# A change to a kernel

A Trainium2 kernel in Tile for eight cores. Each change is traced through the code before it is run; then its result is given, and at the end why.

## The inputs

From the reference program:

~~~python
kernel_name = 'mk_audio_tower_d1_tok_audfeat2048_r4_d5baf7'
~~~

The reference program's inputs, by name, type and shape, before any split over the cores:

~~~text
x: bfloat16 [8, 750, 320]
L0_tok_ln_pre_g: bfloat16 [640]
L0_tok_ln_pre_b: bfloat16 [640]
L0_tok_router_w: bfloat16 [8, 640]
L0_tok_router_b: bfloat16 [8]
L0_tok_shared_w12: bfloat16 [256, 640]
L0_tok_shared_w3: bfloat16 [512, 128]
L0_tok_experts_w12: bfloat16 [8, 256, 640]
L0_tok_experts_w3: bfloat16 [8, 512, 128]
L0_tok_ln_post_g: bfloat16 [512]
L0_tok_ln_post_b: bfloat16 [512]
L0_attn_Wq: bfloat16 [2048, 512]
L0_attn_bq: bfloat16 [2048]
L0_attn_Wk: bfloat16 [512, 512]
L0_attn_bk: bfloat16 [512]
L0_attn_Wv: bfloat16 [512, 512]
L0_attn_bv: bfloat16 [512]
L0_attn_Wo: bfloat16 [512, 2048]
L0_ffn_gate_w: bfloat16 [8, 512]
L0_ffn_w_gate: bfloat16 [8, 512, 352]
L0_ffn_w_up: bfloat16 [8, 512, 352]
L0_ffn_w_down: bfloat16 [8, 352, 512]
L0_ffn_shgate_w: bfloat16 [512]
L0_ffn_shw_gate: bfloat16 [512, 704]
L0_ffn_shw_up: bfloat16 [512, 704]
L0_ffn_shw_down: bfloat16 [704, 512]
~~~

## The kernel

This version passes the check below.

~~~python
from concourse import libnrt, mybir
import concourse.bass as bass
from concourse.masks import make_identity
BF = mybir.dt.bfloat16
F32 = mybir.dt.float32
F16 = mybir.dt.float16
ACT = mybir.ActivationFunctionType
ALU = mybir.AluOpType
AX = mybir.AxisListType
T = 375
NT = [128, 128, 119]
E = 8
HF = 352
HS = 704
CAP = 128
REG = 384
NS = E * REG
EP = 2
PC = E - EP
ND = EP * REG
def input_shard_spec():
    return {"x": (("core_a", "core_b", "hbm"), None, None)}
def kernel(tc, ins, outs):
    nc = tc.nc
    out = outs[0]
    x = ins["x"]
    with tc.sbuf_pool(name="w", bufs=1) as wp, tc.sbuf_pool(name="c", bufs=1) as cp, \
            tc.sbuf_pool(name="s", bufs=2) as sp, tc.psum_pool(name="ps", bufs=1) as psp, \
            tc.tile_pool(name="dram", bufs=1, space=bass.MemoryType.DRAM) as dp:
        def bank(tag, bufs, shape, dt):
            t = psp.tile([128, 512 if dt == F32 else 1024], dt, name=tag, tag=tag, bufs=bufs)
            f = 1
            for v in shape[1:]:
                f *= v
            t = t[0:shape[0], 0:f]
            return t.rearrange("p (a b) -> p a b", a=shape[1]) if len(shape) == 3 else t
        def mm(shape, dt=F32):
            return bank("mm", 4, shape, dt)
        def acct(shape, dt=F32):
            return bank("acc", 3, shape, dt)
        def sm(shape, dt=F32):
            return bank("sm", 1, shape, dt)
        aw = tc.alloc_tile_pool(name="aw", bufs=1)
        tp = tc.alloc_tile_pool(name="tok", bufs=1)
        def after(inst, dep):
            tc.add_manual_dep(inst.ins, dep.ins.name, mybir.DependencyInfo(mybir.DependencyClass.Sync, mybir.DependencyReason.DATA),
                              reason="order")
        def order(inst, dep):
            tc.add_manual_dep(inst.ins, dep.ins.name, mybir.DependencyInfo(mybir.DependencyClass.NoSync, mybir.DependencyReason.SCHED_ONLY),
                              reason="order")
        pid = nc.partition_id()
        idb = cp.tile([128, 128], BF, name="idb")
        make_identity(nc, idb[:])
        idh = cp.tile([128, 128], F16, name="idh")
        make_identity(nc, idh[:])
        mhalf = cp.tile([128, 1], F32, name="mhalf")
        nc.vector.memset(mhalf[:], -0.5)
        ones = cp.tile([128, 128], BF, name="ones")
        nc.vector.memset(ones[:], 1.0)
        dum = cp.tile([128, 1], F32, name="dum")
        nc.scalar.activation(out=dum[:], in_=mhalf[:], func=ACT.Silu)
        pwm = bank("sm", 1, [128, 512], F32)
        def warm_up(c, w, dep=None):
            for v in range(c):
                m_ = (nc.tensor.matmul(pwm[:, 0:w * 128], lhsT=ones[:], rhs=ones[:].unsqueeze(1).to_broadcast([128, w, 128]), start=True, stop=True))
                if dep is not None and v == 0:
                    after(m_, dep)
        warm_up(12, 4)
        xt = tp.tile([128, 3, 640], BF, name="xt")
        xr = x[0].rearrange("(t two) d -> t (two d)", two=2)
        nc.sync.dma_start(out=xt[:, 0, :], in_=xr[0:128, :])
        nc.sync.dma_start(out=xt[:, 1, :], in_=xr[128:256, :])
        nc.gpsimd.dma_start(out=xt[0:119, 2, :], in_=xr[256:375, :])
        nc.gpsimd.dma_start(out=xt[119:128, 2, :], in_=xr[0:9, :])
        rows = cp.tile([10, 128], BF, name="rows")
        rowb = cp.tile([16, 128], BF, name="rowb")
        rw = cp.tile([8, 640], BF, name="rw")
        rb_bc = cp.tile([128, 8], BF, name="rb_bc")
        gw = cp.tile([9, 512], BF, name="gw")
        pg = cp.tile([128, 512], BF, name="pg")
        pb = cp.tile([128, 512], BF, name="pb")
        bk = cp.tile([128, 512], BF, name="bk")
        bvb = cp.tile([128, 512], BF, name="bvb")
        nc.scalar.dma_start(out=rows[0:5, :], in_=ins["L0_tok_ln_pre_g"].rearrange("(k p) -> k p", p=128))
        nc.scalar.dma_start(out=rows[5:10, :], in_=ins["L0_tok_ln_pre_b"].rearrange("(k p) -> k p", p=128))
        nc.scalar.dma_start(out=rw[:], in_=ins["L0_tok_router_w"][:, :])
        w12T = tp.tile([128, 5, 9 * 256], BF, name="w12T")
        w3T = tp.tile([128, 1, 9 * 512], BF, name="w3T")
        wkT = aw.tile([128, 4, 512], BF, name="wkT", tag="wkT")
        wvT = aw.tile([128, 4, 512], BF, name="wvT", tag="wvT")
        wqT = aw.tile([128, 4, 2048], BF, name="wqT", tag="wqT")
        woT = aw.tile([128, 16, 512], BF, name="woT", tag="woT")
        wgf = wp.tile([128, 4 * E * HF + 32], BF, name="wg")
        wuf = wp.tile([128, 4 * E * HF + 32], BF, name="wu")
        nc.vector.memset(wgf[:, 4 * E * HF:], 0.0)
        nc.vector.memset(wuf[:, 4 * E * HF:], 0.0)
        wg = wgf[:, 0:4 * E * HF].rearrange("p (k e h) -> p k e h", k=4, e=E)
        wu = wuf[:, 0:4 * E * HF].rearrange("p (k e h) -> p k e h", k=4, e=E)
        swg = wp.tile([128, 4, 768], BF, name="swg")
        swu = wp.tile([128, 4, 640], BF, name="swu")
        swd = wp.tile([128, 6, 512], BF, name="swd")
        nc.sync.dma_start_transpose(out=w12T[:, :, 2048:2304], in_=ins["L0_tok_shared_w12"][:, :])
        xT = tp.tile([128, 5, 384], BF, name="xT", tag="xa")
        nc.sync.dma_start_transpose(out=xT[:, :, 0:256], in_=xr[0:256, :])
        nc.sync.dma_start(out=rb_bc[:], in_=ins["L0_tok_router_b"][:].partition_broadcast(128))
        w12f = ins["L0_tok_experts_w12"].rearrange("e r d -> (e r) d")
        for e in range(0, E, 2):
            nc.sync.dma_start_transpose(out=w12T[:, :, e * 256:(e + 2) * 256], in_=w12f[e * 256:(e + 2) * 256, :])
        nc.sync.dma_start_transpose(out=w3T[:, :, 4096:4608], in_=ins["L0_tok_shared_w3"][:, :])
        nc.sync.dma_start_transpose(out=w3T[:, :, 0:4096], in_=ins["L0_tok_experts_w3"].rearrange("e o h -> (e o) h"))
        for t_, n_ in ((pg, "L0_tok_ln_post_g"), (pb, "L0_tok_ln_post_b")):
            nc.sync.dma_start(out=t_[:], in_=ins[n_][:].partition_broadcast(128))
        nc.sync.dma_start(out=bk[:], in_=ins["L0_attn_bk"][:].partition_broadcast(128))
        nc.sync.dma_start(out=bvb[:], in_=ins["L0_attn_bv"][:].partition_broadcast(128))
        nc.sync.dma_start(out=rowb[:], in_=ins["L0_attn_bq"].rearrange("(k p) -> k p", p=128))
        nc.sync.dma_start(out=gw[0:8, :], in_=ins["L0_ffn_gate_w"][:, :])
        nc.sync.dma_start(out=gw[8:9, :], in_=ins["L0_ffn_shgate_w"][:].unsqueeze(0))
        nc.sync.dma_start_transpose(out=wkT[:], in_=ins["L0_attn_Wk"][:, :])
        nc.sync.dma_start_transpose(out=wvT[:], in_=ins["L0_attn_Wv"][:, :])
        nc.sync.dma_start_transpose(out=wqT[:], in_=ins["L0_attn_Wq"][:, :])
        nc.sync.dma_start_transpose(out=woT[:], in_=ins["L0_attn_Wo"][:, :])
        upr = ins["L0_ffn_shw_up"].rearrange("(k p) h -> p k h", p=128)
        nc.sync.dma_start(out=swg[:, :, 0:704], in_=ins["L0_ffn_shw_gate"].rearrange("(k p) h -> p k h", p=128))
        nc.sync.dma_start(out=swg[:, :, 704:768], in_=upr[:, :, 640:704])
        nc.sync.dma_start(out=swu[:], in_=upr[:, :, 0:640])
        nc.sync.dma_start(out=swd[:, 0:5, :], in_=ins["L0_ffn_shw_down"][0:640, :].rearrange("(k p) h -> p k h", p=128))
        nc.sync.dma_start(out=swd[64:128, 5, :], in_=ins["L0_ffn_shw_down"][640:704, :])
        def load_gu(v):
            k = v // 2
            wt, nm = ((wg, "L0_ffn_w_gate"), (wu, "L0_ffn_w_up"))[v % 2]
            return nc.sync.dma_start(out=wt[:, k, :, :], in_=ins[nm][:, k * 128:(k + 1) * 128, :].rearrange("e p h -> p e h"))
        last_stat = [None, None]
        def stats(src_chunks, n, eps, dep=None):
            st = sp.tile([128, len(src_chunks), 6], F32, name="st", bufs=3)
            for c, a in enumerate(src_chunks):
                bs = nc.vector.bn_stats(out=st[:n, c, :], in_=a)
                if dep is not None:
                    after(bs, dep)
            mv = sp.tile([128, 2], F32, name="mv", bufs=3)
            nc.vector.bn_aggr(out=mv[:n, :], in_=st[:n])
            rs = sp.tile([128, 1], F32, name="rs", bufs=3)
            last_stat[0] = nc.vector.tensor_scalar_add(rs[:n], mv[:n, 1:2], eps)
            last_stat[1] = nc.gpsimd.tensor_tensor(out=rs[:n], in0=rs[:n], in1=mhalf[:n], op=ALU.pow)
            return mv, rs
        def normalize(dst, src, mv, rs, n):
            return nc.vector.tensor_scalar(out=dst, in0=src, scalar1=mv[:n, 0:1], scalar2=rs[:n, 0:1],
                                           op0=ALU.subtract, op1=ALU.mult)
        def normalize_act(dst, src, mv, rs, n):
            nm = sp.tile([128, 1], F32, name="nm", bufs=3)
            nc.gpsimd.tensor_scalar(out=nm[:n], in0=mv[:n, 0:1], scalar1=rs[:n, 0:1], scalar2=-1.0, op0=ALU.mult, op1=ALU.mult)
            nc.scalar.activation(out=dst, in_=src, func=ACT.Identity, scale=rs[:n, 0:1], bias=nm[:n, 0:1])
        colv = cp.tile([128, 10], F32, name="colv")
        bq1 = cp.tile([128, 16], F32, name="bq1")
        nbq = cp.tile([128, 16], F32, name="nbq")
        bqc = cp.tile([128, 16], F32, name="bqc")
        rwT = cp.tile([128, 5, 8], BF, name="rwT")
        gwT = cp.tile([128, 4, 9], BF, name="gwT")
        nxT = tp.tile([128, 5, 384], F16, name="nxT")
        n16 = cp.tile([128, 3, 640], F16, name="n16", tag="hn")
        combT = cp.tile([16, 384], F16, name="combT")
        ln = cp.tile([128, 3, 512], F16, name="ln")
        sel = cp.tile([16, 8, 128], BF, name="sel")
        c1 = cp.tile([128, 8], F32, name="c1")
        c0 = cp.tile([128, 8], F32, name="c0")
        prs = cp.tile([128, 4, 32], F32, name="prs")
        mvs, rss = [], []
        def pre_ln(i, dep=None):
            mv, rs = stats([xt[:, i, 0:320], xt[:, i, 320:640]], 128, 1e-6, dep)
            mvs.append(mv)
            rss.append(rs)
            return normalize(n16[:, i, :], xt[:, i, :], mv, rs, 128)
        pre_ln(0)
        norm1 = pre_ln(1)
        tri = cp.tile([128, 128], BF, name="tri")
        nc.gpsimd.affine_select(out=tri[:], in_=ones[:], compare_op=ALU.is_gt, fill=0.0, base=0,
                                pattern=[[1, 128]], channel_multiplier=-1)
        iota8 = cp.tile([128, 8], F32, name="iota8")
        nc.gpsimd.iota(iota8[:], pattern=[[1, 8]], base=0, channel_multiplier=0, allow_small_or_imprecise_dtypes=True)
        xg = dp.tile([NS, 512], F16, name="xg")
        yd = dp.tile([ND, 512], BF, name="yd")
        wt = dp.tile([NS, 2], F32, name="wt")
        p = mm([128, 10], BF)
        nc.tensor.transpose(p[:], rows[:], idb[0:10, 0:10])
        nc.scalar.copy(colv[:], p[:])
        p = mm([128, 5, 8], BF)
        for k in range(5):
            nc.tensor.transpose(p[:, k, :], rw[:, k * 128:(k + 1) * 128], idb[0:8, 0:8])
        nc.scalar.copy(rwT[:], p[:])
        rgb = cp.tile([128, 2, 5, 8], F32, name="rgb")
        rg = cp.tile([128, 5, 32], BF, name="rg")
        for v in range(2):
            nc.gpsimd.tensor_tensor(out=rgb[:, v], in0=rwT[:], in1=colv[:, v * 5:v * 5 + 5].unsqueeze(2).to_broadcast([128, 5, 8]), op=ALU.mult)
            nc.gpsimd.tensor_copy(rg[:, :, v * 16:v * 16 + 8], rgb[:, v])
            last_rg = nc.gpsimd.tensor_tensor(out=rg[:, :, v * 16 + 8:v * 16 + 16], in0=rgb[:, v], in1=rg[:, :, v * 16:v * 16 + 8], op=ALU.subtract)
        id2 = cp.tile([16, 8], BF, name="id2")
        after(nc.gpsimd.tensor_tensor(out=id2[:], in0=idb[0:16, 0:8], in1=idb[0:16, 8:16], op=ALU.add), last_rg)
        nc.gpsimd.tensor_copy(sel[:], id2[:].unsqueeze(2).to_broadcast([16, 8, 128]))
        def pre_T(k, i0, i1):
            p = (acct if k < 3 else mm)([128, (i1 - i0) * 128], F16)
            for i in range(i0, i1):
                nc.tensor.transpose(p[:, (i - i0) * 128:(i - i0 + 1) * 128], n16[:, i, k * 128:(k + 1) * 128], idh[:])
            dst = nxT[:, k, i0 * 128:i1 * 128]
            if k % 2 == 1:
                return nc.scalar.activation(out=dst, in_=p[:], func=ACT.Identity, scale=colv[:, k:k + 1], bias=colv[:, 5 + k:6 + k])
            else:
                return nc.vector.tensor_scalar(out=dst, in0=p[:], scalar1=colv[:, k:k + 1], scalar2=colv[:, 5 + k:6 + k],
                                        op0=ALU.mult, op1=ALU.add)
        evs = [pre_T(k, 0, 2) for k in range(5)]
        warm_up(6, 1, norm1)
        pre_ln(2, evs[4])
        actT = tp.tile([128, 9, 384], F16, name="actT", tag="xa")
        eorder = [8] + list(range(8))
        gmm = [None]
        def tok_gu(es, t0, w):
            c = len(es) * w
            g = mm([128, c])
            u = mm([128, c])
            for dst, off in ((g, 0), (u, 128)):
                for v, e in enumerate(es):
                    for k in range(5):
                        gmm[0] = nc.tensor.matmul(dst[:, v * w:(v + 1) * w], lhsT=w12T[:, k, e * 256 + off:e * 256 + off + 128],
                                         rhs=nxT[:, k, t0:t0 + w], start=k == 0, stop=k == 4)
            s = sp.tile([128, 512], F32, name="st_", bufs=2)
            lsilu = nc.scalar.activation(out=s[:, 0:c], in_=g[:], func=ACT.Silu)
            if es[0] < 8:
                cb = acct([128, c])
                for v, e in enumerate(es):
                    nc.tensor.matmul(cb[:, v * w:(v + 1) * w], lhsT=sel[:, e, :], rhs=combT[:, t0:t0 + w], start=True, stop=True)
                nc.vector.tensor_mul(s[:, 0:c], s[:, 0:c], cb[:])
            nc.vector.tensor_mul(actT[:, es[0]:es[0] + len(es), t0:t0 + w], s[:, 0:c].rearrange("p (e t) -> p e t", t=w),
                                 u[:].rearrange("p (e t) -> p e t", t=w))
            return lsilu
        lmm = tok_gu([8], 0, 256)
        p = mm([128, 5, 128], BF)
        for k in range(5):
            nc.tensor.transpose(p[:, k, :], xt[:, 2, k * 128:(k + 1) * 128], idb[:])
        nc.vector.tensor_copy(xT[:, :, 256:384], p[:])
        pr = sm([128, 4, 32])
        for i in range(4):
            for k in range(5):
                rm = nc.tensor.matmul(pr[:, i, :], lhsT=xT[:, k, i * 128:(i + 1) * 128] if i < 3 else ones[:], rhs=rg[:, k, :], start=k == 0, stop=k == 4)
                if i == 0 and k == 0:
                    after(rm, lmm)
        lg = cp.tile([128, 3, 8], F32, name="lg")
        mx = cp.tile([128, 3, 8], F32, name="mx")
        ex = cp.tile([128, 3, 8], F32, name="ex")
        mk = cp.tile([128, 3, 8], F32, name="mk")
        z = cp.tile([128, 3], F32, name="z")
        d = cp.tile([128, 3], F32, name="d")
        comb = cp.tile([128, 3, 16], F16, name="comb")
        nc.vector.tensor_copy(prs[:], pr[:])
        nc.vector.tensor_add(lg[:], prs[:, 0:3, 0:8], prs[:, 0:3, 8:16])
        nc.vector.scalar_tensor_tensor(out=c1[:], in0=prs[:, 3, 0:8], scalar=-1.0, in1=prs[:, 3, 8:16], op0=ALU.mult, op1=ALU.subtract)
        nc.vector.tensor_add(c0[:], prs[:, 3, 16:24], prs[:, 3, 24:32])
        nc.vector.tensor_add(c0[:], c0[:], rb_bc[:])
        for i in range(3):
            nc.vector.scalar_tensor_tensor(out=lg[:, i, :], in0=c1[:], scalar=mvs[i][:, 0:1], in1=lg[:, i, :], op0=ALU.mult, op1=ALU.add)
            nc.vector.scalar_tensor_tensor(out=lg[:, i, :], in0=lg[:, i, :], scalar=rss[i][:, 0:1], in1=c0[:], op0=ALU.mult, op1=ALU.add)
        for i in range(3):
            nc.vector.max(out=mx[:, i, :], in_=lg[:, i, :])
        nc.vector.tensor_sub(ex[:], lg[:], mx[:, :, 0:1].to_broadcast([128, 3, 8]))
        nc.scalar.activation(out=ex[:], in_=ex[:], func=ACT.Tanh, scale=0.5)
        et = cp.tile([128, 3, 8], F32, name="et")
        nc.vector.tensor_scalar(out=et[:], in0=ex[:], scalar1=-1.0, scalar2=1.0, op0=ALU.mult, op1=ALU.add)
        nc.vector.reciprocal(et[:], et[:])
        nc.vector.scalar_tensor_tensor(out=ex[:], in0=ex[:], scalar=1.0, in1=et[:], op0=ALU.add, op1=ALU.mult)
        nc.vector.tensor_tensor(out=mk[:], in0=lg[:], in1=mx[:, :, 1:2].to_broadcast([128, 3, 8]), op=ALU.is_ge)
        nc.vector.tensor_reduce(out=z[:], in_=ex[:], axis=AX.X, op=ALU.add)
        nc.vector.tensor_mul(ex[:], ex[:], mk[:])
        nc.vector.tensor_reduce(out=d[:], in_=ex[:], axis=AX.X, op=ALU.add)
        nc.vector.scalar_tensor_tensor(out=d[:], in0=z[:], scalar=1e-20, in1=d[:], op0=ALU.mult, op1=ALU.add)
        nc.vector.reciprocal(d[:], d[:])
        nc.vector.tensor_mul(ex[:], ex[:], d[:].unsqueeze(2).to_broadcast([128, 3, 8]))
        nc.vector.tensor_copy(comb[:, :, 0:8], ex[:])
        nc.vector.tensor_sub(comb[:, :, 8:16], ex[:], comb[:, :, 0:8])
        pc = sm([16, 384], F16)
        for i in range(3):
            nc.tensor.transpose(pc[:, i * 128:(i + 1) * 128], comb[:, i, :], idh[:])
        nc.vector.tensor_copy(combT[:], pc[:])
        for e in range(0, 8, 2):
            tok_gu([e, e + 1], 0, 256)
            if e == 4:
                for k in range(5):
                    pre_T(k, 2, 3)
        tiles = list(range(3))
        lT = cp.tile([128, 4, 384], F16, name="lT")
        sk = cp.tile([128, 3, 512], BF, name="sk")
        va = cp.tile([128, 3, 4, 130], BF, name="va")
        nc.gpsimd.memset(va[:, :, :, 128:130], 1.0)
        h = cp.tile([128, 3, 512], F32, name="h", tag="hn")
        chain = []
        def w3_stage(i):
            n = 128
            acc = acct([128, 512])
            for q, e in enumerate(eorder):
                nc.tensor.matmul(acc[:n, :], lhsT=actT[:, e, i * 128:i * 128 + n], rhs=w3T[:, 0, e * 512:(e + 1) * 512],
                                 start=q == 0, stop=q == 8)
            mv, rs = stats([acc[:n, :]], n, 1e-6)
            nc.vector.scalar_tensor_tensor(out=h[:n, i, :], in0=acc[:n, :], scalar=mv[:n, 0:1], in1=pg[:n, :],
                                           op0=ALU.subtract, op1=ALU.mult)
            nc.vector.scalar_tensor_tensor(out=h[:n, i, :], in0=h[:n, i, :], scalar=rs[:n, 0:1], in1=pb[:n, :],
                                           op0=ALU.mult, op1=ALU.add)
            mv, rs = stats([h[:n, i, :]], n, 1e-5)
            if i == 2:
                chain.append(last_stat[0])
                chain.append(normalize(ln[:n, i, :], h[:n, i, :], mv, rs, n))
                chain.append(last_stat[1])
            else:
                normalize_act(ln[:n, i, :], h[:n, i, :], mv, rs, n)
        def kv_T(i):
            p = mm([128, 4, 128], F16)
            for k in range(4):
                nc.tensor.transpose(p[:, k, :], ln[:, i, k * 128:(k + 1) * 128], idh[:])
            nc.scalar.copy(lT[:, :, i * 128:(i + 1) * 128], p[:])
        def kv_stage(i):
            pk = mm([128, 512])
            pv = mm([128, 512])
            if i < 2:
                nc.tensor.matmul(pk[:], lhsT=ones[0:1, :], rhs=bk[0:1, :], start=True, stop=False)
            for k in range(4):
                nc.tensor.matmul(pk[:], lhsT=lT[:, k, i * 128:(i + 1) * 128], rhs=wkT[:, k, :], start=i == 2 and k == 0, stop=k == 3)
            for k in range(4):
                nc.tensor.matmul(pv[:], lhsT=lT[:, k, i * 128:(i + 1) * 128], rhs=wvT[:, k, :], start=k == 0, stop=k == 3)
            ek = sp.tile([128, 512], BF, name="ek")
            kp = pk
            if i == 2:
                kp = sp.tile([128, 512], F32, name="kp")
                nc.vector.tensor_add(kp[:], pk[:], bk[:])
            nc.scalar.activation(out=ek[:], in_=kp[:], func=ACT.Relu, scale=-1.0)
            nc.scalar.activation(out=ek[:], in_=ek[:], func=ACT.Exp, scale=-1.0)
            st_ = nc.vector.scalar_tensor_tensor(out=sk[:, i, :], in0=kp[:], scalar=1.0, in1=ek[:], op0=ALU.add, op1=ALU.max)
            if i < 2:
                order(st_, chain[i])
            nc.scalar.copy(va[:, i, :, 0:128], pv[:].rearrange("p (g e) -> p g e", g=4))
            vb = nc.gpsimd.tensor_add(va[:, i, :, 0:128], va[:, i, :, 0:128], bvb[:].rearrange("p (g e) -> p g e", g=4))
            if i < 2:
                order(vb, chain[2])
        w3_stage(0)
        w3_stage(1)
        nc.vector.memset(actT[:, :, T:384], 0.0)
        tok_gu([8], 256, 119)
        tok_gu([0, 1, 2, 3], 256, 119)
        lsilu = tok_gu([4, 5, 6, 7], 256, 119)
        after(nc.scalar.activation(out=dum[:], in_=dum[:], func=ACT.Exp), lsilu)
        p = sm([128, 16], BF)
        order(nc.tensor.transpose(p[:], rowb[:], idb[0:16, 0:16]), gmm[0])
        nc.vector.tensor_scalar_add(bq1[:], p[:], 1.0)
        nc.vector.tensor_copy(bqc[:], p[:])
        nc.vector.tensor_scalar_mul(nbq[:], p[:], -1.0)
        p = sm([128, 4, 10], BF)
        for k in range(4):
            order(nc.tensor.transpose(p[:, k, 0:9], gw[:, k * 128:(k + 1) * 128], idb[0:9, 0:9]), gmm[0])
        nc.vector.tensor_copy(gwT[:], p[:, :, 0:9])
        kv_T(0)
        kv_T(1)
        w3_stage(2)
        tp.release()
        wdp = tc.alloc_tile_pool(name="wdp", bufs=1)
        tp2 = tc.alloc_tile_pool(name="att", bufs=1)
        wd = wdp.tile([128, E, 3, 512], BF, name="wd")
        attT = tp2.tile([128, 16, 384], F16, name="attT")
        sqT = tp2.tile([128, 8, 384], BF, name="sqT")
        kv = cp.tile([128, 4, 130], BF, name="kv")
        nc.gpsimd.memset(sqT[:, :, T:384], 1.0)
        def kv_group(g):
            pkv = acct([128, 2, 130])
            for v in range(2):
                for i in range(3):
                    n = NT[i]
                    nc.tensor.matmul(pkv[:, v, :], lhsT=sk[:n, i, (g + v) * 128:(g + v + 1) * 128], rhs=va[:n, i, g + v, :], start=i == 0, stop=i == 2)
            if g == 0:
                nc.vector.tensor_copy(kv[:, 0:2, :], pkv[:])
            else:
                nc.scalar.copy(kv[:, 2:4, :], pkv[:])
        def q_mm(pq, hh, t0, t1):
            for k in range(4):
                nc.tensor.matmul(pq[:, t0:t1], lhsT=wqT[:, k, hh * 128:(hh + 1) * 128], rhs=lT[:, k, t0:t1], start=k == 0, stop=k == 3)
        def q_head(hh):
            if hh in early:
                pq = early[hh]
                q_mm(pq, hh, 256, T)
            else:
                pq = mm([128, 384])
                q_mm(pq, hh, 0, T)
            eq = sp.tile([128, 384], BF, name="eq", bufs=3)
            if hh == 1:
                nc.vector.tensor_scalar(out=eq[:, 0:T], in0=pq[:, 0:T], scalar1=bqc[:, hh:hh + 1], scalar2=0.0, op0=ALU.add, op1=ALU.min)
                nc.scalar.activation(out=eq[:, 0:T], in_=eq[:, 0:T], func=ACT.Exp)
            else:
                nc.scalar.activation(out=eq[:, 0:T], in_=pq[:, 0:T], func=ACT.Relu, scale=-1.0, bias=nbq[:, hh:hh + 1])
                nc.scalar.activation(out=eq[:, 0:T], in_=eq[:, 0:T], func=ACT.Exp, scale=-1.0)
            return nc.vector.scalar_tensor_tensor(out=sqT[:, hh % 8, 0:T], in0=pq[:, 0:T], scalar=bq1[:, hh:hh + 1], in1=eq[:, 0:T], op0=ALU.add, op1=ALU.max)
        rns = {}
        def att_group(g, i):
            n = 128
            if i == 0:
                pn = sm([128, 3, 4])
                for ii in range(3):
                    for j in range(4):
                        hh = g * 4 + j
                        nc.tensor.matmul(pn[:, ii, j:j + 1], lhsT=sqT[:, hh % 8, ii * 128:(ii + 1) * 128], rhs=kv[:, g, 128:129], start=True, stop=True)
                rn = sp.tile([128, 3, 4], F32, name="rn", bufs=2)
                nc.vector.tensor_scalar_add(rn[:], pn[:], 1e-6)
                nc.vector.reciprocal(rn[:], rn[:])
                rns[g] = rn
            rn = rns[g][:, i, :]
            po = acct([128, 4, 128])
            for j in range(4):
                hh = g * 4 + j
                nc.tensor.matmul(po[:n, j, :], lhsT=sqT[:, hh % 8, i * 128:i * 128 + n], rhs=kv[:, g, 0:128], start=True, stop=True)
            at = tp2.tile([128, 512], F16, name="at", bufs=5)
            nc.vector.tensor_mul(at[:n, :].rearrange("p (j e) -> p j e", j=4), po[:n],
                                 rn.unsqueeze(2).to_broadcast([n, 4, 128]))
            if g < 3:
                nc.sync.dma_start_transpose(out=attT[:, g * 4:(g + 1) * 4, i * 128:(i + 1) * 128], in_=at[:])
            return at
        def att_T(i, at):
            p = mm([128, 4, 128], F16)
            for j in range(4):
                nc.tensor.transpose(p[:, j, :], at[:, j * 128:(j + 1) * 128], idh[:])
            nc.scalar.copy(attT[:, 12:16, i * 128:(i + 1) * 128], p[:])
        load_gu(0)
        load_gu(1)
        early = {}
        kv_stage(0)
        kv_stage(1)
        for hh in range(3):
            early[hh] = acct([128, 384])
            q_mm(early[hh], hh, 0, 256)
        kv_T(2)
        kv_stage(2)
        for g in range(4):
            lq = q_head(g * 4)
            if g < 2:
                after(load_gu(g + 2), lq)
            if g == 1:
                zt = sp.tile([128, 512], F16, name="zt", tag="l2lo", bufs=3)
                nc.gpsimd.memset(zt[:], 0.0)
                after(nc.sync.dma_start(out=xg[:].rearrange("(s p) d -> p s d", p=REG)[0:128], in_=zt[:].unsqueeze(1).to_broadcast([128, 8, 512])), lq)
                after(nc.sync.dma_start(out=wt[:].flatten().rearrange("(p f) -> p f", p=128), in_=zt[:, 0:NS * 4 // 128].bitcast(F32)), lq)
            q_head(g * 4 + 1)
            if g == 0:
                kv_group(0)
                kv_group(2)
            else:
                att_group(g - 1, 0)
            q_head(g * 4 + 2)
            if g > 0:
                att_group(g - 1, 1)
            last_q = q_head(g * 4 + 3)
            if g > 0:
                att_group(g - 1, 2)
        dum2 = cp.tile([128, 1], F32, name="dum2")
        after(nc.scalar.activation(out=dum2[:], in_=mhalf[:], func=ACT.Silu), last_q)
        for v in (4, 5, 6, 7):
            after(load_gu(v), last_q)
        for j in range(2):
            after(nc.sync.dma_start(out=wd[:, :, j, :], in_=ins["L0_ffn_w_down"][:, j * 128:(j + 1) * 128, :].rearrange("e p h -> p e h")), last_q)
        after(nc.sync.dma_start(out=wd[0:96, :, 2, :], in_=ins["L0_ffn_w_down"][:, 256:352, :].rearrange("e p h -> p e h")), last_q)
        h2 = h
        l2 = ln
        l2T = lT
        hm = cp.tile([128, 3, 8], F32, name="hm")
        scat = []
        wsc = []
        base8 = cp.tile([1, 8], BF, name="base8")
        nc.gpsimd.tensor_scalar_mul(base8[:], iota8[0:1, :], float(REG))
        ok2 = cp.tile([128, 3, 2], F32, name="ok2")
        wk = cp.tile([128, 3, 2], F32, name="wk")
        slotg = cp.tile([128, 3, 2], mybir.dt.uint32, name="slotg")
        hi8 = cp.tile([128, 3, 8], mybir.dt.uint32, name="hi8")
        oh = cp.tile([128, 3, 2, 8], F32, name="oh")
        msk = cp.tile([128, 3, 8], BF, name="msk")
        th = cp.tile([128, 3], F32, name="th")
        tw = cp.tile([128, 3, 2], F32, name="tw")
        wts = cp.tile([128, 3, 3], F32, name="wts")
        op = cp.tile([128, 3, 2, 8], F32, name="op")
        ef = cp.tile([128, 3, 2], F32, name="ef")
        pos = cp.tile([128, 3, 2], F32, name="pos")
        wtk = cp.tile([128, 3, 2, 2], F32, name="wtk")
        nc.gpsimd.iota(wtk[:, :, :, 1], pattern=[[128, 3], [0, 2]], base=0, channel_multiplier=1, allow_small_or_imprecise_dtypes=True)
        sl2 = cp.tile([128, 3, 2], F32, name="sl2")
        slot = cp.tile([128, 3, 2], mybir.dt.uint32, name="slot")
        def wo_part(pw, i, h0, h1):
            n = 128
            for hh in range(h0, h1):
                nc.tensor.matmul(pw[:n], lhsT=attT[:, hh, i * 128:i * 128 + n], rhs=woT[:, hh, :], start=hh == 0, stop=hh == 15)
        def wo_post(pw, i):
            n = 128
            nc.vector.tensor_add(h2[:n, i, :], pw[:n], h[:n, i, :])
            mv, rs = stats([h2[:n, i, :]], n, 1e-5)
            normalize(l2[:n, i, :], h2[:n, i, :], mv, rs, n)
            l2n = sp.tile([128, 512], F32, name="kp")
            normalize_act(l2n[:n, :], h2[:n, i, :], mv, rs, n)
            l2lo = sp.tile([128, 512], F16, name="l2lo", tag="l2lo", bufs=3)
            (nc.vector if i == 2 else nc.gpsimd).tensor_sub(l2lo[:n, :], l2n[:n, :], l2[:n, i, :])
            return l2lo
        def l2_stage(i, l2lo):
            n = NT[i]
            p = mm([128, 4, 128], F16)
            for k in range(4):
                nc.tensor.transpose(p[:, k, :], l2[:, i, k * 128:(k + 1) * 128], idh[:])
            nc.scalar.copy(l2T[:, :, i * 128:(i + 1) * 128], p[:])
            p = mm([128, 4, 128], F16)
            for k in range(4):
                nc.tensor.transpose(p[:, k, :], l2lo[:, k * 128:(k + 1) * 128], idh[:])
            loT = sp.tile([128, 4, 128], F16, name="loT", bufs=2)
            nc.vector.tensor_copy(loT[:], p[:])
            pl = sm([128, 9])
            for k in range(4):
                nc.tensor.matmul(pl[:], lhsT=l2T[:, k, i * 128:(i + 1) * 128], rhs=gwT[:, k, :], start=k == 0, stop=False)
            for k in range(4):
                nc.tensor.matmul(pl[:], lhsT=loT[:, k, :], rhs=gwT[:, k, :], start=False, stop=k == 3)
            nc.vector.max(out=hm[:, i, :], in_=pl[:, 0:8])
            nc.vector.max_index(out=hi8[:, i, :], in_max=hm[:, i, :], in_values=pl[:, 0:8])
            nc.scalar.activation(out=tw[:, i, 1:2], in_=pl[:, 8:9], func=ACT.Tanh, scale=0.5)
            nc.vector.tensor_tensor(out=oh[:, i], in0=iota8[:].unsqueeze(1).to_broadcast([128, 2, 8]),
                                    in1=hi8[:, i, 0:2].unsqueeze(2).to_broadcast([128, 2, 8]), op=ALU.is_equal)
            nc.vector.tensor_add(msk[:, i, :], oh[:, i, 0, :], oh[:, i, 1, :])
            pp = sm([128, 8])
            nc.tensor.matmul(pp[:], lhsT=ones[0:1, :], rhs=base8[0:1, :], start=True, stop=False)
            for j in range(i):
                nc.tensor.matmul(pp[:], lhsT=ones[:], rhs=msk[:, j, :], start=False, stop=False)
            nc.tensor.matmul(pp[:], lhsT=tri[:n, :], rhs=msk[:n, i, :], start=False, stop=True)
            nc.vector.tensor_tensor(out=op[:, i], in0=oh[:, i], in1=pp[:].unsqueeze(1).to_broadcast([128, 2, 8]), op=ALU.mult)
            with nc.allow_low_precision(reason="one small integer and zeros"):
                ls = nc.vector.tensor_reduce(out=slot[:, i, :], in_=op[:, i], axis=AX.X, op=ALU.add)
            for k in range(2):
                scat.append(nc.gpsimd.indirect_dma_start(
                    out=xg[:], out_offset=bass.IndirectOffsetOnAxis(ap=slot[:n, i, k:k + 1], axis=0),
                    in_=l2[:n, i, :], in_offset=None, bounds_check=NS - 1, oob_is_err=False))
            return ls
        def weights(ls):
            order(nc.vector.tensor_sub(th[:], hm[:, :, 0], hm[:, :, 1]), ls)
            nc.scalar.activation(out=tw[:, :, 0], in_=th[:], func=ACT.Tanh, scale=0.5)
            order(nc.gpsimd.tensor_copy(sl2[:], slot[:]), scat[5])
            nc.gpsimd.tensor_scalar(out=wts[:, :, 0], in0=tw[:, :, 0], scalar1=0.5, scalar2=0.5, op0=ALU.mult, op1=ALU.add)
            nc.gpsimd.tensor_scalar(out=wts[:, :, 1], in0=tw[:, :, 0], scalar1=-0.5, scalar2=0.5, op0=ALU.mult, op1=ALU.add)
            order(nc.gpsimd.tensor_scalar(out=wts[:, :, 2], in0=tw[:, :, 1], scalar1=0.5, scalar2=0.5, op0=ALU.mult, op1=ALU.add), scat[5])
            nc.gpsimd.tensor_copy(wtk[:, :, :, 0], wts[:, :, 0:2])
            order(nc.gpsimd.tensor_copy(ef[:], hi8[:, :, 0:2]), scat[5])
            nc.gpsimd.tensor_scalar(out=pos[:], in0=ef[:], scalar1=float(-REG), scalar2=None, op0=ALU.mult)
            nc.gpsimd.tensor_add(pos[:], pos[:], sl2[:])
            nc.gpsimd.tensor_scalar(out=ok2[:], in0=pos[:], scalar1=float(CAP), scalar2=None, op0=ALU.is_lt)
            nc.gpsimd.tensor_scalar(out=ef[:], in0=ef[:], scalar1=float(EP), scalar2=None, op0=ALU.is_lt)
            nc.gpsimd.tensor_mul(ok2[:], ok2[:], ef[:])
            nc.gpsimd.tensor_mul(wk[:], wts[:, :, 0:2], ok2[:])
            nc.gpsimd.tensor_mul(ef[:], sl2[:], ok2[:])
            nc.gpsimd.tensor_copy(slotg[:], ef[:])
            for i in range(3):
                for k in range(2):
                    wsc.append(nc.gpsimd.indirect_dma_start(
                        out=wt[:], out_offset=bass.IndirectOffsetOnAxis(ap=slot[:NT[i], i, k:k + 1], axis=0),
                        in_=wtk[:NT[i], i, k, :], in_offset=None, bounds_check=NS - 1, oob_is_err=False))
        pw = [mm([128, 512]) for i in range(3)]
        wo_part(pw[0], 0, 0, 8)
        ats = [att_group(3, i) for i in range(3)]
        wo_part(pw[1], 1, 0, 8)
        att_T(0, ats[0])
        wo_part(pw[0], 0, 8, 16)
        lo0 = wo_post(pw[0], 0)
        att_T(1, ats[1])
        wo_part(pw[2], 2, 0, 8)
        wo_part(pw[1], 1, 8, 16)
        lo1 = wo_post(pw[1], 1)
        att_T(2, ats[2])
        wo_part(pw[2], 2, 8, 12)
        l2_stage(0, lo0)
        wo_part(pw[2], 2, 12, 16)
        with tc.high_priority():
            lo2 = wo_post(pw[2], 2)
        tp2.release()
        f2 = tc.alloc_tile_pool(name="ffn", bufs=1)
        shT = f2.tile([128, 6, 384], BF, name="shT")
        xgT = f2.tile([128, 4, E * CAP], F16, name="xgT")
        def shared_gu(j, t0, t1):
            w = t1 - t0
            bk_ = acct if t0 == 0 and j % 2 == 1 else mm
            g = bk_([128, w])
            for k in range(4):
                nc.tensor.matmul(g[:], lhsT=swg[:, k, j * 128:(j + 1) * 128], rhs=l2T[:, k, t0:t1], start=k == 0, stop=k == 3)
            s = sp.tile([128, 384], BF, name="s", bufs=3)
            if j == 5:
                nc.scalar.activation(out=s[64:128, 0:w], in_=g[0:64], func=ACT.Silu)
                return nc.vector.tensor_mul(shT[64:128, j, t0:t1], s[64:128, 0:w], g[64:128])
            u = bk_([128, w])
            for k in range(4):
                nc.tensor.matmul(u[:], lhsT=swu[:, k, j * 128:(j + 1) * 128], rhs=l2T[:, k, t0:t1], start=k == 0, stop=k == 3)
            nc.scalar.activation(out=s[:, 0:w], in_=g[:], func=ACT.Silu)
            return nc.vector.tensor_mul(shT[:, j, t0:t1], s[:, 0:w], u[:])
        nc.gpsimd.memset(shT[:, :, T:384], 0.0)
        for j in range(6):
            shared_gu(j, 0, 128)
            if j == 2:
                l2_stage(1, lo1)
        for j in range(6):
            if j == 1:
                with tc.high_priority():
                    ls = l2_stage(2, lo2)
                weights(ls)
            shared_gu(j, 128, 256)
        for j in range(6):
            last_sh = shared_gu(j, 256, T)
        pt = sm([128, 8])
        for j in range(3):
            nc.tensor.matmul(pt[:], lhsT=ones[:NT[j], :], rhs=msk[:NT[j], j, :], start=j == 0, stop=j == 2)
        cnt = cp.tile([128, 1], F32, name="cnt")
        cnti = cp.tile([128, 1], mybir.dt.int32, name="cnti")
        nc.vector.tensor_reduce(out=cnt[:], in_=pt[:], axis=AX.X, op=ALU.max)
        nc.vector.tensor_copy(cnti[:], cnt[:])
        HV = (slice(0, 256), slice(256, 512))
        def shared_down(i, v):
            acc = (acct if v == 0 else mm)([128, 256])
            for j in range(6):
                q = 64 if j == 5 else 0
                lm = nc.tensor.matmul(acc[:], lhsT=shT[q:, j, i * 128:(i + 1) * 128], rhs=swd[q:, j, HV[v]], start=j == 0, stop=j == 5)
            nc.vector.scalar_tensor_tensor(out=h2[:, i, HV[v]], in0=acc[:], scalar=wts[:, i, 2:3], in1=h2[:, i, HV[v]], op0=ALU.mult, op1=ALU.add)
            return lm
        for a_ in range(6):
            for b_ in range(a_):
                tc.declare_no_dep(scat[a_].ins, scat[b_].ins, reason="every token has a slot of its own")
                tc.declare_no_dep(wsc[a_].ins, wsc[b_].ins, reason="every token has a slot of its own")
        for e in range(E):
            ld = nc.sync.dma_start_transpose(out=xgT[:, :, e * CAP:(e + 1) * CAP], in_=xg[e * REG:e * REG + CAP, :])
            for a_ in range(6):
                tc.add_manual_dep(ld.ins, scat[a_].ins.name, mybir.DependencyInfo(mybir.DependencyClass.Sync, mybir.DependencyReason.DATA), reason="gathered rows")
        for i in range(3):
            last_c = shared_down(i, 0)
        over = nc.values_load(cnti[0:1, 0:1], min_val=0, max_val=T)
        with tc.If(over > CAP):
            fc = sp.tile([128, 3, 8], F16, name="fc", bufs=1)
            fw = sp.tile([128, 2], F32, name="fw")
            fo = sp.tile([128, 2, 8], F32, name="fo")
            nc.vector.memset(fc[96:128, 2, :], 0.0)
            for i in range(3):
                n = NT[i]
                nc.vector.tensor_scalar(out=fw[:n], in0=pos[:n, i, :], scalar1=float(CAP), scalar2=None, op0=ALU.is_ge)
                nc.vector.tensor_mul(fw[:n], fw[:n], wts[:n, i, 0:2])
                nc.vector.tensor_tensor(out=fo[:n], in0=oh[:n, i], in1=fw[:n].unsqueeze(2).to_broadcast([n, 2, 8]), op=ALU.mult)
                nc.vector.tensor_add(fc[:n, i, :], fo[:n, 0, :], fo[:n, 1, :])
            pc = sm([8, 384], F16)
            for i in range(3):
                order(nc.tensor.transpose(pc[:, i * 128:(i + 1) * 128], fc[:, i, :], idh[:]), last_c)
            nc.vector.tensor_copy(combT[0:8, :], pc[:])
            selv = sel[:].rearrange("p e c -> p (e c)")
            wdv = wd[:].rearrange("p e j d -> p (e j d)")
            with tc.For_i(0, E, 1) as e:
                fa = []
                for j in range(3):
                    m = min(128, HF - j * 128)
                    g = mm([128, T])
                    u = mm([128, T])
                    for k in range(4):
                        nc.tensor.matmul(g[:m], lhsT=wgf[:, bass.ds(e * HF + (k * E * HF + j * 128), m)], rhs=l2T[:, k, 0:T], start=k == 0, stop=k == 3)
                    for k in range(4):
                        nc.tensor.matmul(u[:m], lhsT=wuf[:, bass.ds(e * HF + (k * E * HF + j * 128), m)], rhs=l2T[:, k, 0:T], start=k == 0, stop=k == 3)
                    if j == 0:
                        cb = sm([128, T])
                        nc.tensor.matmul(cb[:], lhsT=selv[0:8, bass.ds(e * 128, 128)], rhs=combT[0:8, 0:T], start=True, stop=True)
                        cbs = sp.tile([128, 384], BF, name="cbs", tag="eq", bufs=3)[:, 0:T]
                        nc.scalar.copy(cbs[:], cb[:])
                    s = sp.tile([128, 384], BF, name="s", bufs=3)
                    nc.scalar.activation(out=s[:m, 0:T], in_=g[:m], func=ACT.Silu)
                    a = sp.tile([128, 384], BF, name="a", bufs=3)
                    nc.vector.tensor_mul(a[:m, 0:T], s[:m, 0:T], u[:m])
                    nc.vector.tensor_mul(a[:m, 0:T], a[:m, 0:T], cbs[:m])
                    fa.append(a)
                for i in range(3):
                    n = NT[i]
                    y = mm([128, 512])
                    for j in range(3):
                        m = min(128, HF - j * 128)
                        nc.tensor.matmul(y[:n, :], lhsT=fa[j][:m, i * 128:i * 128 + n], rhs=wdv[:m, bass.ds(e * 1536 + j * 512, 512)], start=j == 0, stop=j == 2)
                    nc.vector.tensor_add(h2[:n, i, :], y[:n, :], h2[:n, i, :])
        for i in range(3):
            shared_down(i, 1)
        axk, axv = [aw.tile([128, 4, 512], BF, name=n_, tag=t).rearrange("p a b -> p (a b)")[:, 0:1920].rearrange("p (a b) -> p a b", a=5)
                    for n_, t in (("axk", "wkT"), ("axv", "wvT"))]
        ev = [aw.tile([128, 4, 8, 256], BF, name=f"every{v}", tag=t) for v, t in enumerate(("wqT", "woT"))]
        gum = []
        def expert_gu(e):
            g = mm([128, 384])
            u = mm([128, 384])
            for (dst, wf) in ((g, wgf), (u, wuf)):
                for j in range(3):
                    for k in range(4):
                        c = (k * E + e) * HF + j * 128
                        nc.tensor.matmul(dst[:, j * 128:(j + 1) * 128], lhsT=wf[:, c:c + 128], rhs=xgT[:, k, e * CAP:(e + 1) * CAP],
                                         start=k == 0, stop=k == 3)
            s = sp.tile([128, 384], BF, name="s", bufs=3)
            nc.scalar.activation(out=s[:], in_=g[:], func=ACT.Silu)
            a = sp.tile([128, 384], BF, name="a", bufs=3) if e < EP else (axk if e < EP + 5 else axv)[:, (e - EP) % 5, :]
            gum.append(nc.vector.tensor_mul(a[:], s[:], u[:]))
            return a
        def expert_down(e, a, v=None):
            w = 512 if v is None else 256
            y = (mm if v == 1 or e == E - 1 else acct)([128, w])
            for j in range(3):
                m = min(128, HF - j * 128)
                nc.tensor.matmul(y[:], lhsT=a[:m, j * 128:(j + 1) * 128], rhs=wd[:m, e, j, :] if v is None else wd[:m, e, j, HV[v]], start=j == 0, stop=j == 2)
            ys = f2.tile([128, 512], BF, name="ys", bufs=2) if v is None else f2.tile([128, 256], BF, name="yh", bufs=2 * PC)
            if e % 2 == 0 or e == E - 1:
                nc.scalar.copy(ys[:], y[:])
            else:
                nc.vector.tensor_copy(ys[:], y[:])
            if v is None:
                nc.sync.dma_start(out=yd[e * REG:e * REG + CAP, :], in_=ys[:])
            else:
                yss[e, v] = ys
        iotat = f2.tile([128, 384], F16, name="iotat")
        nc.gpsimd.iota(iotat[:], pattern=[[1, 384]], base=0, channel_multiplier=0, allow_small_or_imprecise_dtypes=True)
        cT = f2.tile([128, PC, 384], F16, name="cT")
        wsl = f2.tile([128, PC, 2], F32, name="wsl")
        nc.sync.dma_start(out=wsl[:], in_=wt[:].rearrange("(e s) c -> s e c", s=REG)[0:CAP, EP:E, :])
        yg = [ev[c // 4][:, 3].rearrange("p (a b) d -> p a (b d)", b=2)[:, c % 4] for c in (0, 1, 2, 4, 5, 6)]
        def gather_rows():
            for i in range(3):
                n = NT[i]
                for k in range(2):
                    nc.gpsimd.indirect_dma_start(
                        out=yg[i * 2 + k][:n], out_offset=None, in_=yd[:],
                        in_offset=bass.IndirectOffsetOnAxis(ap=slotg[:n, i, k:k + 1], axis=0), bounds_check=ND - 1, oob_is_err=False)
        def add_rows(i):
            n = NT[i]
            for k in range(2):
                nc.vector.scalar_tensor_tensor(out=h2[:n, i, :], in0=yg[i * 2 + k][:n], scalar=wk[:n, i, k:k + 1], in1=h2[:n, i, :],
                                               op0=ALU.mult, op1=ALU.add)
        def comb(acc, i, e, v):
            nc.tensor.matmul(acc[:], lhsT=cT[:, e - EP, i * 128:(i + 1) * 128], rhs=yss[e, v][:], start=e == EP, stop=e == E - 1)
        mine = sk
        def finish(acc, i, v):
            nc.vector.tensor_add(mine[:, i, HV[v]], acc[:], h2[:, i, HV[v]])
        yss = {}
        am = {}
        for e in range(E):
            am[e] = expert_gu(e)
            if e > 0:
                expert_down(e - 1, am[e - 1], 0 if e > EP else None)
                if e == EP:
                    gather_rows()
            for v in range(PC):
                if e == min(5 + v // 2, E - 1):
                    order(nc.vector.tensor_scalar(out=cT[:, v, :], in0=iotat[:], scalar1=wsl[:, v, 1:2], scalar2=wsl[:, v, 0:1],
                                                  op0=ALU.is_equal, op1=ALU.mult), gum[e])
        acc = [acct([128, 256]) for i in range(3)]
        for i in range(3):
            add_rows(i)
        for e in range(EP, E - 2):
            for i in range(3):
                comb(acc[i], i, e, 0)
        expert_down(E - 1, am[E - 1], 0)
        for i in range(3):
            comb(acc[i], i, E - 2, 0)
        for i in range(3):
            comb(acc[i], i, E - 1, 0)
            finish(acc[i], i, 0)
        for e in range(EP, E):
            expert_down(e, am[e], 1)
        for i in range(3):
            acc[i] = acct([128, 256])
            for e in range(EP, E):
                comb(acc[i], i, e, 1)
            finish(acc[i], i, 1)
        pieces = [(i, v) for v in range(2) for i in range(3)]
        every = [ev[v][:, i] for i, v in pieces]
        inv = {libnrt.physical_to_logical_core_id(p, 0): p for p in range(128)}
        for i, v in pieces:
            n = NT[i]
            nc.scalar.dma_start(out=out[0, i * 128:i * 128 + n, HV[v]], in_=mine[:n, i, HV[v]])
        with tc.collective(replica_groups=[list(range(8))], shared_outs=every, sems=6) as cc:
            for arm in tc.SwitchCoreId([mybir.EngineType.Pool], n=128):
                r = arm.logical % 8
                root = inv[arm.logical - r]
                to = libnrt.PhysicalAddress.from_phys(root)
                for c, (i, v) in enumerate(pieces):
                    if r > 0:
                        cc.remote_dma(every[c][:, r, :], mine[:, i, HV[v]], remote_sem=cc.sems[c], pid=to.pnc, routing_id=to.rid,
                                      dma_engine_mask=libnrt.get_dma_mask_from_physical(arm.pa.phys, root))
                if r == 0:
                    cc.wait_entry_barrier(synchronizes=every)
                    for c in range(6):
                        inc = sum(bin(libnrt.get_dma_mask_from_physical(inv[arm.logical + v], root)).count("1") for v in range(1, 8))
                        cc.wait_inc(cc.sems[c], inc, acquire=[every[c]])
        with tc.If(pid == 0):
            for c, (i, v) in enumerate(pieces):
                n = NT[i]
                nc.sync.dma_start(out=out[1:8, i * 128:i * 128 + n, HV[v]].rearrange("b t d -> t b d"), in_=every[c][:n, 1:8, :])
        f2.release()
        wdp.release()
        aw.release()
~~~

## The check

Each version is built for the chip and then run in the instruction-level simulator with its race detector on. The run must end, and the outputs must be finite and agree with the reference within bounds. A version can fail by a data race, a semaphore race, a deadlock, NaN or inf, wrong values, a read of memory that it has not written, or a refusal by the build. The simulator fills memory that was never written with NaN and refuses most reads of bytes that still belong to an earlier tile. Tile gives a tile its slot at its first write; tiles of one tag take their slots in the order in which the code first writes them, while other ready work may be reordered; a deadlock over slots is found when the kernel is built. The race detector takes semaphore waits and drains, with what follows from them, as order. Queue order serves between TensorE's matmuls and transposes, except in the row-tile case below; on another engine it does not order a compute instruction's write after an earlier compute instruction's read, whatever the distance. It also counts as data races, when nothing orders them, two engines on one PSUM bank and 32-partition quadrant, reads included; two matmuls from different row tiles of one tiling mode into one bank and quadrant; and two Pool instructions in which different Q7 cores both read or both write the same 16 partitions, the cores being counted from each operand's start partition. A wait on an engine's compute instruction covers its earlier compute instructions. Most reads of SBUF or PSUM bytes last written under another tensor's name are refused, padding included.

## Change 1, to the kernel above

~~~diff
--- before.py
+++ after.py
@@ -462,6 +462,7 @@
         l2T = lT
         hm = cp.tile([128, 3, 8], F32, name="hm")
         scat = []
+        lmk = {}
         wsc = []
         base8 = cp.tile([1, 8], BF, name="base8")
         nc.gpsimd.tensor_scalar_mul(base8[:], iota8[0:1, :], float(REG))
@@ -505,18 +506,20 @@
             for k in range(4):
                 nc.tensor.transpose(p[:, k, :], l2lo[:, k * 128:(k + 1) * 128], idh[:])
             loT = sp.tile([128, 4, 128], F16, name="loT", bufs=2)
-            nc.vector.tensor_copy(loT[:], p[:])
+            lc = nc.vector.tensor_copy(loT[:], p[:])
+            if i > 0:
+                order(lc, lmk[i - 1])
             pl = sm([128, 9])
             for k in range(4):
                 nc.tensor.matmul(pl[:], lhsT=l2T[:, k, i * 128:(i + 1) * 128], rhs=gwT[:, k, :], start=k == 0, stop=False)
             for k in range(4):
                 nc.tensor.matmul(pl[:], lhsT=loT[:, k, :], rhs=gwT[:, k, :], start=False, stop=k == 3)
             nc.vector.max(out=hm[:, i, :], in_=pl[:, 0:8])
+            lmk[i] = nc.vector.tensor_scalar(out=msk[:, i, :], in0=pl[:, 0:8], scalar1=hm[:, i, 1:2], scalar2=None, op0=ALU.is_ge)
             nc.vector.max_index(out=hi8[:, i, :], in_max=hm[:, i, :], in_values=pl[:, 0:8])
             nc.scalar.activation(out=tw[:, i, 1:2], in_=pl[:, 8:9], func=ACT.Tanh, scale=0.5)
             nc.vector.tensor_tensor(out=oh[:, i], in0=iota8[:].unsqueeze(1).to_broadcast([128, 2, 8]),
                                     in1=hi8[:, i, 0:2].unsqueeze(2).to_broadcast([128, 2, 8]), op=ALU.is_equal)
-            nc.vector.tensor_add(msk[:, i, :], oh[:, i, 0, :], oh[:, i, 1, :])
             pp = sm([128, 8])
             nc.tensor.matmul(pp[:], lhsT=ones[0:1, :], rhs=base8[0:1, :], start=True, stop=False)
             for j in range(i):
@@ -723,7 +726,7 @@
         def add_rows(i):
             n = NT[i]
             for k in range(2):
-                nc.vector.scalar_tensor_tensor(out=h2[:n, i, :], in0=yg[i * 2 + k][:n], scalar=wk[:n, i, k:k + 1], in1=h2[:n, i, :],
+                (nc.gpsimd if i == 2 else nc.vector).scalar_tensor_tensor(out=h2[:n, i, :], in0=yg[i * 2 + k][:n], scalar=wk[:n, i, k:k + 1], in1=h2[:n, i, :],
                                                op0=ALU.mult, op1=ALU.add)
         def comb(acc, i, e, v):
             nc.tensor.matmul(acc[:], lhsT=cT[:, e - EP, i * 128:(i + 1) * 128], rhs=yss[e, v][:], start=e == EP, stop=e == E - 1)
@@ -739,7 +742,7 @@
                 if e == EP:
                     gather_rows()
             for v in range(PC):
-                if e == min(5 + v // 2, E - 1):
+                if e == min(4 + v // 2, E - 1):
                     order(nc.vector.tensor_scalar(out=cT[:, v, :], in0=iotat[:], scalar1=wsl[:, v, 1:2], scalar2=wsl[:, v, 0:1],
                                                   op0=ALU.is_equal, op1=ALU.mult), gum[e])
         acc = [acct([128, 256]) for i in range(3)]
~~~

### Trace

1. The hunks in order.
 - `lmk = {}`: a Python dict, no memory.
 - `l2_stage`: names the `loT` copy `lc` and adds a NoSync edge to `lmk[i - 1]` when `i > 0`.
 - `l2_stage`: writes `msk[:, i, :]` (BF, [128, 8]) from PSUM `pl[:, 0:8]` and scalar `hm[:, i, 1:2]`, in place of the removed `tensor_add` of the two `oh` halves.
 - `add_rows`: for i = 2, both `scalar_tensor_tensor` calls move to Pool, touching `yg[4]`, `yg[5]`, `wk`, `h2[:119, 2, :]`.
 - `cT` builds: the starting trip moves from 5 to 4.

2. Edge `order(lc, lmk[i - 1])`. The calls come as `l2_stage(0, lo0)`, `l2_stage(1, lo1)`, `l2_stage(2, lo2)`. At i = 0 no lookup is made; at i = 1 key 0 exists; at i = 2 key 1 exists. Both ends are `nc.vector` instructions, so a NoSync edge relies only on queue placement and carries no data.

3. Can the edge close a cycle over slots? `lc` of stage 2 holds an "mm" bank (4 bufs) until `lmk[1]` issues. `lmk[1]` needs `pl` of stage 1, which needs `l2T`, `loT` and the "sm" bank, all first written earlier in code. "sm" has one buffer, with order pl(0), pp(0), pl(1), pp(1), pl(2). pl(1) waits only for pp(0)'s reader `op`, which precedes it. Every edge points to later code, also under `tc.high_priority()`, so no cycle forms.

4. New mask values. `nc.vector.max(out=hm[:, i, :], in_=pl[:, 0:8])` puts eight maxima in order; entry 1 is the second. `is_ge` against it marks the top two, the same two that `max_index` gives for columns 0:2. Could the value differ from the old sum? Only on an exact fp32 tie at second place, where three ones would appear; the logits are fp32 sums of a hi and a lo part, so a tie is improbable. 1.0 and 0.0 are exact in BF.

5. Operands: one PSUM tensor input, one [128, 1] F32 scalar in SBUF, output in SBUF. The Trainium skill's PSUM page allows one PSUM tensor input on VectorE. The scalar is a same-engine read after write, which that engine does not order by itself; `hm` is a tracked tile, so Tile sets the wait. `pl` is also read by the ScalarE Tanh on `pl[:, 8:9]`; the same-bank pair is serialised by Tile.

6. Readers of `msk`: `rhs=msk[:, j, :]` for j < i uses 128 rows, and `msk[:n, i, :]` and `pt` use `NT` rows. The new write covers all 128 rows, as all rows of `pl` are matmul output. The last trip, i = 2, uses 119. `oh` is still written before `op` and the `If` block read it. Nothing lost its writer.

7. `add_rows(2)` on Pool. All operands are in SBUF: `yg` BF, `wk` F32, `h2` F32; no PSUM, so the Pool ban does not apply. Is `scalar_tensor_tensor` with mult and add accepted there? The Trainium skill does not say; Pool already runs two-operation `tensor_scalar` and two-input `tensor_tensor` here, which makes support plausible but does not settle it.

8. Q7 cores: every operand starts at partition 0, so core k touches only partitions 16k to 16k+15 in both calls. The second call reads `h2` that the first wrote, on the same core and tracked. Earlier writer: `shared_down(2, 1)` on Vector; later reader: `finish(acc[2], 2, v)` on Vector. Both are cross-engine dependencies on `h2`, and Tile draws waits.

9. `yg[4]` and `yg[5]` come from `gather_rows`, issued at e = 2 on Pool. The Pool add waits on those DMAs; they need `yd` from experts 0 and 1, which do not depend on the add. Rows 0 to 118 are gathered and read with the same `n`. No hang, no unwritten read.

10. `cT` trips: v = 0, 1 at e = 4; v = 2, 3 at e = 5; v = 4, 5 at e = 6; none at 7. All six are built once. `gum[4]` exists after `expert_gu(4)`. `wsl` is loaded before the loop from `wt`, whose scatters depend on `weights`, not on experts. `comb` reads `cT` only after the loop. This closes.

11. The riskiest new access is the Pool update of `h2[:119, 2, :]`, ordered by the tracked tile between `shared_down` and `finish`. The remaining doubt is a build refusal of that instruction on Pool, with an exact tie far behind. The forecast is a pass.

Verdict before the run: it passes the check (chance of passing: 82 in 100).

### Result

The version was refused by the build.

~~~text
ValueError: I-2169: Engine Pool is invalid for TensorScalarPtr instruction. Must be DVE. A scalar_tensor_tensor runs only on the Vector engine (DVE), and the compiler refuses the program. Use nc.vector.scalar_tensor_tensor
~~~

## Trying a fix

The build message names engine Pool and the TensorScalarPtr instruction, and says that a scalar_tensor_tensor runs only on the Vector engine. The line of the change that sets it off is `(nc.gpsimd if i == 2 else nc.vector).scalar_tensor_tensor(...)` in `add_rows`: at i = 2 it issues two such instructions on Pool, for k = 0 and 1. Every other scalar_tensor_tensor printed is on `nc.vector`. The repair has to supply h2 + wk * yg on Pool in instructions that it takes. `normalize_act` already gives Pool a `tensor_scalar` with a per-partition scalar, and `kv_stage` gives it a `tensor_add`. A product in an F32 `kp` tile followed by an add keeps the work on Pool, where a return to Vector would drop that part of the change.

~~~diff
--- before.py
+++ after.py
@@ -727,6 +727,11 @@
             n = NT[i]
             for k in range(2):
-                (nc.gpsimd if i == 2 else nc.vector).scalar_tensor_tensor(out=h2[:n, i, :], in0=yg[i * 2 + k][:n], scalar=wk[:n, i, k:k + 1], in1=h2[:n, i, :],
-                                               op0=ALU.mult, op1=ALU.add)
+                if i == 2:
+                    yw = sp.tile([128, 512], F32, name="kp")
+                    nc.gpsimd.tensor_scalar(out=yw[:n, :], in0=yg[i * 2 + k][:n], scalar1=wk[:n, i, k:k + 1], scalar2=None, op0=ALU.mult)
+                    nc.gpsimd.tensor_add(h2[:n, i, :], yw[:n, :], h2[:n, i, :])
+                else:
+                    nc.vector.scalar_tensor_tensor(out=h2[:n, i, :], in0=yg[i * 2 + k][:n], scalar=wk[:n, i, k:k + 1], in1=h2[:n, i, :],
+                                                   op0=ALU.mult, op1=ALU.add)
         def comb(acc, i, e, v):
             nc.tensor.matmul(acc[:], lhsT=cT[:, e - EP, i * 128:(i + 1) * 128], rhs=yss[e, v][:], start=e == EP, stop=e == E - 1)
~~~

No scalar_tensor_tensor is left on Pool. The two products take the two existing `kp` slots, free after the last `l2n` reader, so no space is added. All operands start at partition 0 and lie in SBUF, and Tile orders product, add and `finish`. The product stays in fp32. What remains is a fault hidden by the refusal, in the new mask or the earlier `cT` builds; neither shows a cycle or a missing writer. Chance of passing: 88 in 100.

The patched version passed the check.

The run confirms that Pool takes a `tensor_scalar` with a per-partition scalar followed by a `tensor_add` here, and that the new mask and the earlier `cT` builds hold in the simulator; the patched version was not run on a chip. The patch cures the fault and keeps every part of the change. It gives up the fused form: Pool gets four instructions for i = 2 instead of two, and uses the `kp` slots. Sending i = 2 back to `nc.vector` would be another mend.

## Why change 1 failed

The deciding rule comes from the build's message: an instruction class belongs to particular engines, and this one belongs to Vector alone. The ban on Pool with PSUM plays no part, since `yg`, `wk` and `h2` are all in SBUF, and neither do shapes, dtypes or data order. Before the change, `add_rows` issued the instruction on `nc.vector` for every i, which kept the line legal.

On a chip. The build refuses this version, so no program exists and nothing reaches a chip.

The trace in hindsight. Step 7 went wrong. It asked the right question, whether `scalar_tensor_tensor` with mult and add is accepted on Pool, and then called support "plausible" because Pool runs two-operation `tensor_scalar` and two-input `tensor_tensor`. Those are other instructions. A form that joins a per-partition scalar with two tensor inputs was taken to follow from them.

The printed code held a hint: in the kernel that passes, each `scalar_tensor_tensor` is issued on `nc.vector`, while `weights` forms `pos` on Pool with a `tensor_scalar` multiply and then a separate `tensor_add`. That is a hint, not proof, but step 7 did not weigh it, and step 11 ranked the refusal as a mere doubt beside a forecast of a pass.

Steps 8 and 9 describe an instruction that was never built. Step 4's tie is not a second fault here: the patched version keeps the `is_ge` mask and passes.

To carry over. When a change moves an instruction to another engine, check that this very instruction is allowed there; `scalar_tensor_tensor` is Vector only, and Pool's acceptance of `tensor_scalar` and `tensor_tensor` says nothing about it.
